# A change to a kernel

A Trainium2 kernel in raw Bass. Each change is traced through the code before it is run; then its result is given, and at the end why.

## The inputs

From the reference program:

~~~python
kernel_name = 'mk_flamingo_gated_d1_seqx_r2_d42bd2'
~~~

The reference program's inputs, by name, type and shape:

~~~text
x: float32 [8, 224, 512]
ctx_1024: float32 [8, 750, 512]
g_xattn: float32 [1]
g_ffn: float32 [1]
L0_xattn_Wq: float32 [512, 512]
L0_xattn_Wkv: float32 [512, 1024]
L0_xattn_Wout: float32 [512, 512]
L0_xattn_gm: float32 [512]
L0_xattn_bm: float32 [512]
L0_xattn_gl: float32 [512]
L0_xattn_bl: float32 [512]
L0_ffn_W_fc: float32 [2048, 512]
L0_ffn_W_proj: float32 [512, 2048]
~~~

## The kernel

This version passes the check below. Parts that the changes do not touch are left out, as marked.

~~~python
from contextlib import ExitStack
import concourse.bass as bass
from concourse import mybir
F32 = mybir.dt.float32
F32R = mybir.dt.float32r
BF16 = mybir.dt.bfloat16
ALU = mybir.AluOpType
ACT = mybir.ActivationFunctionType
AX = mybir.AxisListType
RMAX = bass.bass_isa.ReduceOp.max
P = 128
EPS = 1e-5
LOWEST = -3.0e38
BETA = 0.9
THRESHOLD = 1.0
STEPS = 5
def flamingo_block(nc, x, ctx_in, g_xattn, g_ffn, Wq, Wkv, Wout, gm, bm, gl, bl, WfcT, WprojT, out):
    B, L, D = x.shape
    T = ctx_in.shape[1]
    F = WfcT.shape[1]
    DH = 64
    HEADS = D // DH
    DC = D // P
    LT = L // 2
    CTX_TILES = 6
    CT = T // CTX_TILES
    TILES = CTX_TILES + 2
    KEYS = T + L
    HALF = (KEYS // 2 + 1) // 2 * 2
    PAIRS = HEADS // 2
    QSCALE = float(DH) ** 0.5
    ROWS = [CT] * CTX_TILES + [LT] * 2
    AT = [t * CT for t in range(CTX_TILES)] + [T, T + LT]
    BANKS = TILES // 2
    PASSES = ((0, 0), (0, 1), (1, 0))
    TG = 512
    GROUPS = -(-B * L // TG)
    LAST_TG = B * L - (GROUPS - 1) * TG
    FC = F // P
# ... lines 40 to 43 left out
    x1_dram = nc.dram_tensor("x1_scratch", (B * L, D), F32, kind="Internal").ap()
    keep = ExitStack()
    with keep:
        def sb(stack, name, shape, dt=F32):
            return stack.enter_context(nc.sbuf_tensor(name, shape, dt))
        def sem(name):
            return keep.enter_context(nc.semaphore(name))
# ... lines 51 to 54 left out
        gate = sb(keep, "gate", [P, 2])
# ... lines 56 to 61 left out
        score = keep.enter_context(nc.psum_tensor("score", [P, BANKS, 512], F32))
        work = [keep.enter_context(nc.psum_tensor(f"work{i}", [P, 512], F32)) for i in range(3)]
        heads_out = keep.enter_context(nc.psum_tensor("heads_out", [P, 512], F32))
# ... lines 65 to 78 left out
        on32 = sb(a, "on32", [P, L])
# ... lines 80 to 84 left out
        zt = sb(bb, "zt", [P, 4, D])
# ... lines 86 to 89 left out
        relu = sb(bb, "relu", [P, 2, TG])
        h32 = sb(bb, "h32", [P, 2, TG])
        fin = sb(bb, "fin", [P, 4, D])
# ... lines 93 to 95 left out
        EARLY = 8
        SLOTS = 8
        PIECES = [("up", j) for j in range(EARLY)]
# ... lines 99 to 102 left out
        WITH = [range(EARLY + 2 * j, min(EARLY + 2 * j + 2, len(PIECES))) for j in range(FC)]
# ... lines 104 to 109 left out
        def tiles_of(last):
            return (LAST_TG if last else TG) // P
        def fin_of(last):
            return zt[:, 4 - LAST_TG // P:, :] if last else fin[:, :, :]
# ... lines 114 to 119 left out
        def up_bank(g, j):
            return score[:, DC - 1, :] if isinstance(g, int) and (g, j) == (0, 1) else work[j % 2]
# ... lines 122 to 162 left out
        ohi_done = sem("ohi_done")
        o_done = sem("o_done")
# ... lines 165 to 172 left out
        fin_in = sem("fin_in")
# ... lines 174 to 182 left out
        up_mm = sem("up_mm")
        relu_done = sem("relu_done")
        h_done = sem("h_done")
        h_hi = sem("h_hi")
        h_lo = sem("h_lo")
        down_mm = sem("down_mm")
        y_mm = sem("y_mm")
        y_done = sem("y_done")
        lif = sem("lif")
        spk_done = sem("spk_done")
        spkT_mm = sem("spkT_mm")
        fin_done = sem("fin_done")
        fin_out = sem("fin_out")
        block = keep.enter_context(nc.Block())
        def tile_src(b, t):
            if t < CTX_TILES:
                return ctx_in[b, AT[t]:AT[t] + CT, :]
            return x[b, (t - CTX_TILES) * LT:(t - CTX_TILES + 1) * LT, :]
        NA = B
        staged = [vals[:, (i % 2) * DC:(i % 2 + 1) * DC, :] for i in range(4)]
        LIF_OPS = 24
        @block.sync
        def _(sp):
            def load_tile(b, t):
                sp.dma_start(xin[0:ROWS[t], t, :], tile_src(b, t)).then_inc(x_in[t], 16)
            def load_residual(b, i):
                sp.dma_start(xres[0:LT, i, :], x[b, i * LT:(i + 1) * LT, :]).then_inc(res_in[i], 16)
            def refill(b):
                for t in range(TILES):
                    sp.wait_ge(tr_done, b * TILES + (t + 1))
                    load_tile(b + 1, t)
            def residual(b, last):
                for i in range(2):
                    sp.wait_ge(x1_done, b * 2 + (i + 1))
                    rows = x1_dram.rearrange("(b i r) d -> b i r d", b=B, i=2)[b, i]
                    sp.dma_start(rows, xres[0:LT, i, :]).then_inc(x1_out[i], 16)
                    sp.wait_ge(x1_out[i], b * 16 + 16)
                    if not last:
                        load_residual(b + 1, i)
            def load_weight(i, w, at):
                sp.dma_start(at, w.rearrange("(k p) n -> p k n", p=P)).then_inc(w_in[i], 16)
            def load_affine(i, *vectors):
                for j, v in enumerate(vectors):
                    sp.dma_start(affine[:, 2 * i + j, :], v.partition_broadcast(P)).then_inc(affine_in[i], 16)
            for t in range(4):
                load_tile(0, t)
# ... lines 229 to 233 left out
            load_weight(1, Wq, staged[1])
            sp.wait_ge(w_lo[0], 1)
            load_weight(2, Wkv[:, D:2 * D], staged[2])
            sp.wait_ge(w_lo[1], 1)
            load_weight(3, Wout, staged[3])
            sp.dma_start(gate_in[:, 0:1], g_xattn).then_inc(small_in, 16)
            sp.dma_start(gate_in[:, 1:2], g_ffn).then_inc(small_in, 16)
            for i in range(2):
                load_residual(0, i)
            refill(0)
            with sp.Fori(1, NA - 1) as b:
                refill(b)
                residual(b - 1, False)
            residual(NA - 2, False)
            def load_z(g, last):
                sp.dma_start(zt[:, 0:tiles_of(last), :], group_rows(x1_dram, g, last)).then_inc(zt_in, 16)
            def load_fin(g, last):
                sp.dma_start(fin_of(last), group_rows(x1_dram, g, last)).then_inc(last_fin_in if last else fin_in, 16)
            def store_fin(g, last):
                for i in range(tiles_of(last)):
                    sp.wait_ge(fin_done, g * 4 + (i + 1))
                    rows = out_flat.rearrange("(t r) d -> t r d", r=P)[g * 4 + i]
                    sp.dma_start(rows, fin_of(last)[:, i, :]).then_inc(fin_out, 16)
            def group(g, next_last):
                sp.wait_ge(zt_mm, g * 4 + 4)
                load_z(g + 1, next_last)
                store_fin(g - 1, False)
                sp.wait_ge(fin_out, g * 64)
                load_fin(g, False)
            def load_piece(n):
                kind, j = PIECES[n]
                if n >= SLOTS:
                    sp.wait_ge(fw_lo, n - SLOTS + 1)
                if kind == "up":
                    sp.dma_start(stage(n).rearrange("p (k f) -> p k f", k=DC),
                                 WfcT.rearrange("(k p) (j f) -> j p k f", p=P, f=P)[j]).then_inc(fw_in[n % SLOTS], 16)
                else:
                    sp.dma_start(stage(n), WprojT[j * P:(j + 1) * P, :]).then_inc(fw_in[n % SLOTS], 16)
            sp.wait_ge(tr_done, NA * TILES)
            load_z(0, False)
            sp.wait_ge(kq_mm, NA * 12)
            sp.wait_ge(v_mm, NA * TILES)
            for n in range(SLOTS - 1):
                load_piece(n)
            sp.wait_ge(s_mm, NA * HEADS * BANKS)
            load_piece(SLOTS - 1)
            for n in range(SLOTS, SLOTS + EARLY):
# ... lines 281 to 283 left out
            for n in range(SLOTS + EARLY, len(PIECES)):
                load_piece(n)
            sp.wait_ge(zt_mm, 4)
            load_z(1, False)
            with sp.Fori(1, GROUPS - 2) as g:
# ... lines 289 to 295 left out
        def _(pe):
# ... lines 297 to 321 left out
            def keys_queries(b, c, us=range(3)):
                cols = slice(c * P, (c + 1) * P)
                for u in us:
                    if c == 0:
                        pe.wait_ge(xlo_done, b * TILES + (6 if u == 0 else 8))
                    elif c == 1:
                        pe.wait_ge(kq_done, b * 12 + 3)
                        if u > 0:
                            pe.wait_ge(x1_done, b * 2)
                    elif c == 2:
                        pe.wait_ge(v_done, b * TILES + (6 + u))
                    else:
                        pe.wait_ge(kq_done, b * 12 + (7 + u))
                    bank = work[((25, 0, 11, 14)[c] + u) % 3]
                    if u < 2:
                        lo, hi = (0, HALF) if u == 0 else (HALF, KEYS)
                        mm = product(bank[:, 0:hi - lo], lambda i, k: wk[:, i, k, cols],
                                     lambda i, k: xT[:, i, k, lo:hi], DC)
                    else:
                        mm = product(bank[:, 0:L], lambda i, k: wq[:, i, k, cols],
                                     lambda i, k: xT[:, i, k, T:KEYS], DC)
                    mm.then_inc(kq_mm, 1)
            def values(b, t):
                if t == 0:
                    pe.wait_ge(w_lo[2], 1)
                if t < 3:
                    pe.wait_ge(kq_done, b * 12 + (4 + t))
                else:
                    pe.wait_ge(v_done, b * TILES + (t - 2))
                product(work[t % 3][0:ROWS[t], :], lambda i, k: xT[:, i, k, AT[t]:AT[t] + ROWS[t]],
                        lambda i, k: wv[:, i, k, :], DC).then_inc(v_mm, 1)
            def scores(b, h):
                s, e = h // 2 % 2, h % 2
                pe.wait_ge(q_both, b * 8 + (2 * (h // 2) + 2))
                for t in range(TILES):
                    if t % 2 == 0:
                        pe.wait_ge(s_copied, (b * HEADS + h) * BANKS - (BANKS - 1 - t // 2 if h else 0))
                    for j in range(2):
                        mm = pe.matmul(score[0:ROWS[t], t // 2, t % 2 * L:(t % 2 + 1) * L],
                                       kst[:, s, e, AT[t]:AT[t] + ROWS[t]], qst[:, s, j, e, :],
                                       start=(j == 0), stop=(j == 1))
                    if t % 2:
                        mm.then_inc(s_mm, 1)
            def attend(b, p):
                pe.wait_ge(v_done, b * TILES + TILES)
                pe.wait_ge(o_done, b * PAIRS + p)
                pe.wait_ge(exp_done, b * HEADS + (2 * p + 2))
                for t in range(TILES):
                    for e in range(2):
                        h = 2 * p + e
                        pe.matmul(heads_out[e * DH:(e + 1) * DH, 0:L], vals[0:ROWS[t], t, h * DH:(h + 1) * DH],
                                  probs[0:ROWS[t], h % 4, t * L:(t + 1) * L],
                                  start=(t == 0), stop=(t == TILES - 1))
                pe.wait_ge(dsum_done, b * (HEADS - 2) + (2, 4, 5, 6)[p])
                if p >= 2:
                    pe.wait_ge(dve_dsum_done, b * 2 + (p - 1))
                for e in range(2):
                    mm = pe.matmul(heads_out[e * DH:(e + 1) * DH, L:2 * L], ones[0:CT, :],
                                   dsum[0:CT, (2 * p + e) % 4, :], start=True, stop=True)
                mm.then_inc(pv_done, 1)
            def out_projection(b, pairs, last):
                if pairs[0] == 0:
                    pe.wait_ge(w_lo[3], 1)
                pe.wait_ge(o_done, b * PAIRS + pairs[-1] + 1)
                for i in range(2):
                    if pairs[0] == 0:
                        if last:
                            pe.wait_ge(z_lo, 4)
                        else:
                            pe.wait_ge(kq_done, b * 12 + (13 + i))
                    for p in pairs:
                        for n, (m, k) in enumerate(PASSES):
                            mm = pe.matmul(work[(28 + i) % 3][0:LT, :], oT[:, m, p, i * LT:(i + 1) * LT],
                                           wo[:, k, p, :], start=(p == 0 and n == 0),
                                           stop=(p == PAIRS - 1 and n == 2))
                    if pairs[-1] == PAIRS - 1:
                        mm.then_inc(wo_mm, 1)
# ... lines 399 to 404 left out
            def up(g, j, last):
                n = LAST_TG if last else TG
                if j < 2:
                    pe.wait_ge(relu_done, g * FC)
                else:
                    pe.wait_ge(relu_done, g * FC + (j - 1))
                pe.wait_ge(fw_lo, PIECES.index(("up", j)) + 1)
                product(up_bank(g, j)[:, 0:n], lambda i, k: wf[:, i, j, k * P:(k + 1) * P],
                        lambda i, k: zT[:, i, k, 0:n], DC).then_inc(up_mm, 1)
            def batch(b, last):
                def ahead(*ts):
                    for t in ts:
                        if not last:
                            transposes(b + 1, t, False)
                        elif t < 4:
                            if t < 3:
                                pe.wait_ge(kq_done, NA * 12 - 2 + t)
                            else:
                                pe.wait_ge(z_lo, t - 2)
                            group_transpose(0, t)
                keys_queries(b, 1, (1, 2))
                values(b, 0)
                values(b, 1)
                scores(b, 2)
                values(b, 2)
                scores(b, 3)
                for t in range(3, TILES):
                    values(b, t)
                keys_queries(b, 2)
                attend(b, 0)
                scores(b, 4)
                scores(b, 5)
                keys_queries(b, 3)
                ahead(0)
                attend(b, 1)
                ahead(1, 2)
                scores(b, 6)
                ahead(3)
                scores(b, 7)
                ahead(4, 5)
                attend(b, 2)
                ahead(6, 7)
                if not last:
                    keys_queries(b + 1, 0)
                else:
                    pe.wait_ge(z_lo, 4)
                    up(0, 0, False)
                out_projection(b, range(PAIRS - 1), last)
                if not last:
                    scores(b + 1, 0)
                attend(b, 3)
                if not last:
                    keys_queries(b + 1, 1, (0,))
                else:
                    pe.wait_ge(s_copied, NA * HEADS * BANKS)
                    up(0, 1, False)
                out_projection(b, range(PAIRS - 1, PAIRS), last)
                if not last:
                    scores(b + 1, 1)
            pe.wait_ge(ident_ready, 4)
            pe.wait_ge(const_ready, 1)
            for t in range(TILES):
                transposes(0, t, True)
            pe.wait_ge(w_lo[0], 1)
            pe.wait_ge(w_lo[1], 1)
            keys_queries(0, 0)
            scores(0, 0)
            scores(0, 1)
            keys_queries(0, 1, (0,))
            with pe.Fori(0, NA - 1) as b:
                batch(b, False)
            batch(NA - 1, True)
            def group_transposes(g, last, first):
                for i in range(tiles_of(last)):
                    if i >= 2:
                        pe.wait_ge(z_lo, g * 4 + (i - 1))
                    elif not first:
                        pe.wait_ge(fin_done, g * 4 - 4)
                    group_transpose(g, i)
            def down(g, j, last):
                n_tok = LAST_TG if last else TG
                pe.wait_ge(h_lo, g * FC + (j + 1))
                if j == 0:
                    pe.wait_ge(y_done, g * DC)
                pe.wait_ge(fw_lo, PIECES.index(("down", j)) + 1)
                for d in range(DC):
                    for n, (w, a_) in enumerate(PASSES):
                        mm = pe.matmul(score[:, d, 0:n_tok], wp[:, w, j, d * P:(d + 1) * P],
                                       hT[:, j % 3, a_, 0:n_tok],
                                       start=(j == 0 and n == 0), stop=(j == FC - 1 and n == 2))
                    if j == FC - 1:
                        mm.then_inc(y_mm, 1)
                    elif d == DC - 1:
                        mm.then_inc(down_mm, 1)
            def spikes_back(g, tiles, last):
                n_tok = LAST_TG if last else TG
                pe.wait_ge(spk_done, g * 2 + 2)
                for i in tiles:
                    if i >= 2:
                        pe.wait_ge(fin_done, g * 4 + (i - 1))
                    elif last:
                        pe.wait_ge(fin_done, g * 4 - 2 + i + 1)
                    bank = (work[2], heads_out)[i % 2][:, 0:D // 2].bitcast(BF16)
                    for k in range(DC):
                        mm = pe.transpose(bank[:, k * P:(k + 1) * P],
                                          spikes[:, k * n_tok + i * P:k * n_tok + (i + 1) * P], ident_b[:, :])
                    mm.then_inc(spkT_mm, 1)
            def group(g, first, next_last):
                pe.wait_ge(z_lo, g * 4 + 4)
                for j in range(FC):
                    if first and j == 2:
                        pe.wait_ge(relu_done, 2)
                    if first and j == 3:
                        pe.wait_ge(x1_done, NA * 2 - 1)
                    if not first or j > 1:
                        up(g, j, False)
                    if j >= 2:
                        down(g, j - 2, False)
                    if not first and j in (13, 14):
                        spikes_back(g - 1, (0, 1) if j == 13 else (2, 3), False)
                if first:
                    pe.wait_ge(x1_done, NA * 2)
                group_transposes(g + 1, next_last, first)
                down(g, FC - 2, False)
                down(g, FC - 1, False)
            def last_group(g):
                pe.wait_ge(z_lo, g * 4 + LAST_TG // P)
                for j in range(FC):
                    up(g, j, True)
                    if j >= 2:
                        down(g, j - 2, True)
                down(g, FC - 2, True)
                down(g, FC - 1, True)
                spikes_back(g - 1, range(4), False)
                spikes_back(g, range(LAST_TG // P), True)
            group(0, True, False)
            with pe.Fori(1, GROUPS - 2) as g:
                group(g, False, False)
            group(GROUPS - 2, False, True)
            last_group(GROUPS - 1)
        @block.scalar
        def _(act):
            def copy_scores(b, h, first=False):
                if h >= 2:
                    act.wait_ge(pv_done, b * PAIRS + h // 2 - 1)
                elif not first:
                    act.wait_ge(pv_done, b * PAIRS - 1)
                for k in range(BANKS):
                    act.wait_ge(s_mm, (b * HEADS + h) * BANKS + (k + 1))
                    r = ROWS[2 * k]
                    act.activation(probs[0:r, h % 4, 2 * k * L:(2 * k + 2) * L], score[0:r, k, 0:2 * L],
                                   ACT.Copy).then_inc(s_copied, 1)
            def exponentials(b, h):
                act.wait_ge(sub_done, (b * HEADS + h) * 2 + 2)
                act.activation(probs[0:CT, h % 4, 0:CTX_TILES * L], probs[0:CT, h % 4, 0:CTX_TILES * L], ACT.Exp)
                act.activation(probs[0:LT, h % 4, CTX_TILES * L:], probs[0:LT, h % 4, CTX_TILES * L:],
                               ACT.Exp).then_inc(exp_done, 1)
            def kq_hi_parts(b, c, *us):
                s = c % 2
                if c == 1:
                    act.wait_ge(s_mm, b * HEADS * BANKS)
                elif c >= 2:
                    act.wait_ge(s_mm, b * HEADS * BANKS + (2 * c - 2) * BANKS)
                for u in us:
                    act.wait_ge(kq_mm, b * 12 + (3 * c + u + 1))
                    bank = work[((25, 0, 11, 14)[c] + u) % 3]
                    for e in range(2):
                        rows = slice(e * DH, (e + 1) * DH)
                        if u < 2:
                            lo, hi = (0, HALF) if u == 0 else (HALF, KEYS)
                            act.activation(kst[rows, s, e, lo:hi], bank[rows, 0:hi - lo],
                                           ACT.Copy).then_inc(kq_hi, 1)
                        else:
                            act.activation(qst[0:DH, s, 0, e, :], bank[rows, 0:L], ACT.Copy, scale=QSCALE)
                            act.activation(qst[DH:P, s, 0, e, :], bank[rows, 0:L], ACT.Copy,
                                           scale=QSCALE).then_inc(kq_hi, 1)
# ... lines 581 to 588 left out
            def scale_tiles(b, *ts):
                act.wait_ge(rstd_done, b * 2 + (ts[0] // 4 + 1))
                for t in ts:
                    act.wait_ge(gain_done, b * TILES + (t + 1))
                    r = ROWS[t]
                    act.activation(xin[0:r, t, :], xin[0:r, t, :], ACT.Copy,
                                   scale=rstd[0:r, t:t + 1]).then_inc(scaled, 1)
            def copy_values(b, *ts):
                act.wait_ge(pv_done, b * PAIRS)
                if ts[0] == 0:
                    act.wait_ge(w_lo[2], 1)
                    act.wait_ge(w_lo[3], 1)
                for t in ts:
                    act.wait_ge(v_mm, b * TILES + (t + 1))
                    act.activation(vals[0:ROWS[t], t, :], work[t % 3][0:ROWS[t], :], ACT.Copy).then_inc(v_done, 1)
            def hi_tile(b, t):
                if t == 0:
                    act.wait_ge(kq_mm, b * 12)
                act.wait_ge(tr_done, b * TILES + (t + 1))
                act.activation(xT[:, 0, :, AT[t]:AT[t] + ROWS[t]],
                               work[(t + 2) % 3][:, :].rearrange("p (k r) -> p k r", k=DC)[:, :, 0:ROWS[t]],
                               ACT.Copy).then_inc(xhi_done, 1)
            def group_hi(g, *tiles):
                for i in tiles:
                    act.wait_ge(zt_mm, g * 4 + (i + 1))
                    act.activation(zT[:, 0, :, i * P:(i + 1) * P],
                                   z_bank(g, i)[:, :].rearrange("p (k r) -> p k r", k=DC),
                                   ACT.Copy).then_inc(z_hi, 1)
            def split_weights(*pieces):
                for n in pieces:
                    act.wait_ge(fw_in[n % SLOTS], 16 * (n // SLOTS + 1))
                    act.activation(piece(n, 0), stage(n), ACT.Copy).then_inc(fw_hi, 1)
            def batch(b, last):
                def ahead(*ts):
                    for t in ts:
                        if not last:
                            hi_tile(b + 1, t)
                        elif t < 4:
                            group_hi(0, t)
                exponentials(b, 0)
                kq_hi_parts(b, 1, 1, 2)
                q_lo_copies(b, 1)
                copy_values(b, 0, 1)
                copy_scores(b, 2)
                exponentials(b, 1)
                copy_values(b, 2)
                copy_scores(b, 3)
                copy_values(b, 3, 4)
                if not last:
                    scale_tiles(b + 1, 0, 1)
                copy_values(b, 5)
                exponentials(b, 2)
                copy_values(b, 6)
                exponentials(b, 3)
                copy_values(b, 7)
                if not last:
                    scale_tiles(b + 1, 2, 3)
# ... lines 646 to 665 left out
                ahead(6, 7)
                if not last:
                    kq_hi_parts(b + 1, 0, 0, 1, 2)
                    q_lo_copies(b + 1, 0)
                    exponentials(b, 6)
                    exponentials(b, 7)
                    copy_scores(b + 1, 0)
                    kq_hi_parts(b + 1, 1, 0)
                    copy_scores(b + 1, 1)
                else:
                    split_weights(1)
                    exponentials(b, 6)
                    split_weights(*range(2, EARLY - 4))
                    exponentials(b, 7)
                    split_weights(*range(EARLY - 4, EARLY))
            def split_hi(i, w):
                act.wait_ge(w_in[i], 16)
                act.activation(w[:, 0], staged[i], ACT.Copy).then_inc(w_hi, 1)
            scale_tiles(0, 0, 1, 2, 3)
            split_hi(0, wk)
# ... lines 686 to 693 left out
                hi_tile(0, t)
            split_hi(2, wv)
            kq_hi_parts(0, 0, 0, 1, 2)
            q_lo_copies(0, 0)
            act.wait_ge(pad_ready, 2)
            copy_scores(0, 0, True)
            split_hi(3, wo)
            copy_scores(0, 1, True)
            kq_hi_parts(0, 1, 0)
            act.wait_ge(small_in, 32)
            act.activation(gate[:, :], gate_in[:, :], ACT.Tanh).then_inc(gate_half, 1)
            with act.Fori(0, NA - 1) as b:
                batch(b, False)
            batch(NA - 1, True)
            def group(g, first, last, next_last):
                n_tok = LAST_TG if last else TG
                for j in range(FC):
                    act.wait_ge(up_mm, g * FC + (j + 1))
                    if j < 2:
                        act.wait_ge(h_done, g * FC)
                    else:
                        act.wait_ge(h_done, g * FC + (j - 1))
                    act.activation(relu[:, j % 2, 0:n_tok], up_bank(g, j)[:, 0:n_tok], ACT.Relu).then_inc(relu_done, 1)
                    act.wait_ge(h_done, g * FC + (j + 1))
                    if first and j == 0:
                        act.wait_ge(wo_mm, NA * 2)
                    if j < 3:
                        act.wait_ge(y_mm, g * DC)
                    else:
                        act.wait_ge(down_mm, g * (FC - 1) + (j - 2))
                    act.activation(hT[:, j % 3, 0, 0:n_tok], h32[:, j % 2, 0:n_tok], ACT.Copy).then_inc(h_hi, 1)
                    if first:
                        split_weights(*WITH[j])
                if not last:
                    group_hi(g + 1, *range(tiles_of(next_last)))
                act.wait_ge(spk_done, g * 2)
                act.wait_ge(fw_lo, len(PIECES))
                for d in range(DC):
                    act.wait_ge(y_mm, g * DC + (d + 1))
                    act.activation(neuron[:, d * n_tok:(d + 1) * n_tok], score[:, d, 0:n_tok],
                                   ACT.Copy).then_inc(y_done, 1)
            act.wait_ge(pv_done, NA * PAIRS)
            group(0, True, False, False)
            with act.Fori(1, GROUPS - 2) as g:
                group(g, False, False, False)
            group(GROUPS - 2, False, False, True)
            group(GROUPS - 1, False, True, False)
        @block.vector
        def _(dve):
            def scale_max(b, h):
                dve.wait_ge(s_copied, (b * HEADS + h + 1) * BANKS)
                dve.wait_ge(maxb_done, b * HEADS + max(h - 1, 0))
                dve.tensor_reduce(mx[0:CT, h % 2, :],
                                  probs[0:CT, h % 4, :].rearrange("p (t l) -> p l t", t=TILES),
                                  AX.X, ALU.max).then_inc(max_done, 1)
            def subtract(b, h):
                dve.wait_ge(maxb_done, b * HEADS + (h + 1))
                for r, lo, n in ((CT, 0, CTX_TILES), (LT, CTX_TILES, 2)):
                    v = probs[0:r, h % 4, lo * L:(lo + n) * L].rearrange("p (t l) -> p t l", t=n)
                    dve.tensor_tensor(v, v, mxb[0:r, h % 2:h % 2 + 1, :].to_broadcast([r, n, L]),
                                      ALU.subtract).then_inc(sub_done, 1)
            def kq_lo_parts(b, c, us=range(3)):
                s = c % 2
                for u in us:
                    bank = work[((25, 0, 11, 14)[c] + u) % 3]
                    for e in range(2):
                        rows = slice(e * DH, (e + 1) * DH)
                        other = slice((1 - e) * DH, (2 - e) * DH)
                        dve.wait_ge(kq_hi, (b * 12 + (3 * c + u)) * 2 + (e + 1))
                        if u < 2:
                            lo, hi = (0, HALF) if u == 0 else (HALF, KEYS)
                            ins = dve.tensor_tensor(kst[other, s, e, lo:hi], bank[rows, 0:hi - lo],
                                                    kst[rows, s, e, lo:hi].bitcast(F32), ALU.subtract)
                        else:
                            ins = dve.scalar_tensor_tensor(qst[rows, s, 1, e, :], bank[rows, 0:L], QSCALE,
                                                           qst[rows, s, 0, e, :].bitcast(F32),
                                                           ALU.mult, ALU.subtract)
                    ins.then_inc(kq_done, 1)
            def normalise(b, p):
                dve.wait_ge(pv_done, b * PAIRS + (p + 1))
                n = b * PAIRS + p
                dve.reciprocal(on32[:, :], heads_out[:, L:2 * L]).then_inc(rden_done, 1)
                dve.wait_ge(rden_done, n + 1)
                dve.tensor_tensor(on32[:, :], heads_out[:, 0:L], on32[:, :], ALU.mult).then_inc(on_done, 1)
                dve.wait_ge(on_done, n + 1)
                dve.wait_ge(wo_mm, b * 2)
                dve.tensor_copy(oT[:, 0, p, :], on32[:, :]).then_inc(ohi_done, 1)
                dve.wait_ge(ohi_done, n + 1)
                dve.tensor_tensor(oT[:, 1, p, :], on32[:, :], oT[:, 0, p, :].bitcast(F32),
                                  ALU.subtract).then_inc(o_done, 1)
# ... lines 784 to 841 left out
            def split_weights(*pieces):
                for n in pieces:
                    dve.wait_ge(fw_hi, n + 1)
                    dve.tensor_tensor(piece(n, 1), stage(n), piece(n, 0).bitcast(F32),
                                      ALU.subtract).then_inc(fw_lo, 1)
            def denominators(b, h):
                n = b * 4 + (h - 5)
                total = dsum[:, h % 4, :]
                tile = lambda t: probs[0:LT, h % 4, t * L:(t + 1) * L]
                dve.wait_ge(exp_done, b * HEADS + (h + 1))
                dve.tensor_reduce(total[0:CT, :], probs[0:CT, h % 4, 0:CTX_TILES * L].rearrange(
                    "p (t l) -> p l t", t=CTX_TILES), AX.X, ALU.add).then_inc(dve_dchain, 1)
                dve.wait_ge(dve_dchain, n + 1)
                dve.tensor_tensor(total[0:LT, :], total[0:LT, :], tile(CTX_TILES), ALU.add).then_inc(dve_dchain, 1)
                dve.wait_ge(dve_dchain, n + 2)
                dve.tensor_tensor(total[0:LT, :], total[0:LT, :], tile(CTX_TILES + 1),
                                  ALU.add).then_inc(dve_dsum_done, 1)
            def batch(b, last):
                def ahead(*ts):
                    for t in ts:
                        if not last:
                            lo_tile(b + 1, t)
                        elif t < 4:
                            group_lo(0, t)
# ... lines 866 to 890 left out
                kq_lo_parts(b, 3, (0,))
                subtract(b, 4)
                kq_lo_parts(b, 3, (1, 2))
                subtract(b, 5)
                ahead(0)
                normalise(b, 1)
                ahead(1, 2)
                scale_max(b, 6)
                ahead(3)
                denominators(b, 5)
                ahead(4, 5)
                if last:
                    split_weights(0)
                scale_max(b, 7)
                ahead(6, 7)
                if last:
                    subtract(b, 6)
                normalise(b, 2)
                if not last:
                    kq_lo_parts(b + 1, 0, (0, 1))
                    subtract(b, 6)
                    kq_lo_parts(b + 1, 0, (2,))
                subtract(b, 7)
                if last:
                    split_weights(*range(1, 4))
                denominators(b, 7)
                if not last:
                    scale_max(b + 1, 0)
                else:
                    split_weights(*range(4, EARLY))
                normalise(b, 3)
                if not last:
                    kq_lo_parts(b + 1, 1, (0,))
                gated_residual(b)
            def first_offset(*ts):
                for t in ts:
                    r, v = ROWS[t], 1 if t < CTX_TILES else 3
                    dve.wait_ge(scaled, t + 1)
                    dve.tensor_tensor(xin[0:r, t, :], xin[0:r, t, :], affine[0:r, v, :],
                                      ALU.add).then_inc(ln_first, 1)
            def split_lo(i, w):
                dve.wait_ge(w_hi, i + 1)
                dve.tensor_tensor(w[:, 1], staged[i], w[:, 0].bitcast(F32), ALU.subtract).then_inc(w_lo[i], 1)
            dve.memset(ones[:, :], 1.0).then_inc(const_ready, 1)
            dve.memset(halfneg[:, :], -0.5).then_inc(const_ready, 1)
# ... lines 936 to 958 left out
            dve.wait_ge(gate_half, 1)
            dve.tensor_scalar(gate[:, 1:2], gate[:, 1:2], 1.0 / STEPS, None, ALU.mult).then_inc(gate_ready, 1)
            with dve.Fori(0, NA - 1) as b:
                batch(b, False)
            batch(NA - 1, True)
            def neuron_op(g, n, last):
                half, k = n // 13, n % 13
                width = DC * (LAST_TG if last else TG) // 2
                y, _, cur, nxt = (neuron[:, i * width:(i + 1) * width] for i in (half, 1, 2, 3))
                s = spikes[:, half * width:(half + 1) * width]
                if n == 0:
                    dve.wait_ge(spkT_mm, g * 4)
                if k == 0:
                    dve.wait_ge(y_done, g * DC + (DC // 2 if half == 0 else DC))
# ... lines 973 to 988 left out
            def finish(g, tiles, last):
                if last:
                    dve.wait_ge(last_fin_in, 16)
                else:
                    dve.wait_ge(fin_in, g * 16 + 16)
                for i in tiles:
                    dve.wait_ge(spkT_mm, g * 4 + (i + 1))
                    bank = (work[2], heads_out)[i % 2][:, 0:D // 2].bitcast(BF16)
                    rows = fin_of(last)[:, i, :]
                    dve.scalar_tensor_tensor(rows, bank, gate[:, 1:2], rows, ALU.mult, ALU.add).then_inc(fin_done, 1)
            def h_lo_part(g, j, last):
                n_tok = LAST_TG if last else TG
                dve.wait_ge(h_hi, g * FC + (j + 1))
                dve.tensor_tensor(hT[:, j % 3, 1, 0:n_tok], h32[:, j % 2, 0:n_tok],
                                  hT[:, j % 3, 0, 0:n_tok].bitcast(F32), ALU.subtract).then_inc(h_lo, 1)
            def group(g, first, next_last):
                for j in range(FC):
                    h_lo_part(g, j, False)
                    if first:
                        split_weights(*WITH[j])
                    elif j < 12:
                        for n in range(26 * j // 12, 26 * (j + 1) // 12):
                            neuron_op(g - 1, n, False)
                    elif j in (13, 14):
                        finish(g - 1, (0, 1) if j == 13 else (2, 3), False)
                    if j == 12:
                        group_statistics(g + 1, next_last)
                    if j == 13:
                        group_centre(g + 1, next_last)
                group_lo(g + 1, *range(tiles_of(next_last)))
            def last_group(g):
                for j in range(FC):
                    h_lo_part(g, j, True)
                    for n in range(26 * j // FC, 26 * (j + 1) // FC):
                        neuron_op(g - 1, n, False)
                finish(g - 1, range(4), False)
                for n in range(26):
                    neuron_op(g, n, True)
                finish(g, range(LAST_TG // P), True)
            group(0, True, False)
            with dve.Fori(1, GROUPS - 2) as g:
                group(g, False, False)
            group(GROUPS - 2, False, True)
            last_group(GROUPS - 1)
        @block.gpsimd
        def _(pool):
            def all_max(b, h, first=False):
                pool.wait_ge(max_done, b * HEADS + (h + 1))
                if h > 0:
                    pool.wait_ge(sub_done, (b * HEADS + h - 1) * 2)
                elif not first:
                    pool.wait_ge(sub_done, (b * HEADS - 1) * 2)
                pool.tensor_tensor(tick[:, 1 + h % 2:2 + h % 2], halfneg[:, 0:1], halfneg[:, 0:1], ALU.mult)
                pool.partition_all_reduce(mxb[:, h % 2, :], mx[:, h % 2, :], P, RMAX).then_inc(maxb_done, 1)
            def denominators(b, h):
                total = dsum[:, h % 4, :]
                tile = lambda t: probs[0:ROWS[t], h % 4, t * L:(t + 1) * L]
                n = (b * (HEADS - 2) + min(h, 5)) * (TILES - 2)
                pool.wait_ge(exp_done, b * HEADS + (h + 1))
                pool.tensor_tensor(total[0:CT, :], tile(0), tile(1), ALU.add).then_inc(dchain, 1)
                for t in range(2, TILES):
                    pool.wait_ge(dchain, n + (t - 1))
                    pool.tensor_tensor(total[0:ROWS[t], :], total[0:ROWS[t], :], tile(t),
                                       ALU.add).then_inc(dchain if t < TILES - 1 else dsum_done, 1)
            def inverse_root(ready, n, done, lo, hi):
                pool.wait_ge(ready, n)
                pool.tensor_tensor(rstd[:, lo:hi], ve[:, lo:hi], halfneg[:, lo:hi], ALU.pow).then_inc(done, 1)
            def layer_norm_root(b, go):
                inverse_root(ve_done, b * 3 + (1 if go == 0 else 3), rstd_done, 4 * go, 4 * go + 4)
            def offset(b, *ts):
                for t in ts:
                    r, v = ROWS[t], 1 if t < CTX_TILES else 3
                    pool.wait_ge(scaled, b * TILES + (t + 1))
                    pool.tensor_tensor(xin[0:r, t, :], xin[0:r, t, :], affine[0:r, v, :],
                                       ALU.add).then_inc(ln_done, 1)
            def batch(b, last):
# ... lines 1065 to 1090 left out
                if not last:
                    all_max(b + 1, 0)
            pool.memset(ident[:, :], 0.0).then_inc(ident_ready, 1)
            pool.memset(ident_b[:, :], 0.0).then_inc(ident_ready, 1)
            pool.wait_ge(ident_ready, 2)
            for m in (ident, ident_b):
                pool.affine_select(out=m[:, :], in_=m[:, :], compare_op=ALU.not_equal, fill=1.0, base=0,
                                   pattern=[[-1, P]], channel_multiplier=1).then_inc(ident_ready, 1)
            pool.wait_ge(const_ready, 3)
            layer_norm_root(0, 0)
            pool.wait_ge(affine_in[0], 32)
            offset(0, 0, 1)
            layer_norm_root(0, 1)
            offset(0, 2, 3)
            pool.wait_ge(w_hi, 2)
            pool.tensor_tensor(wq[:, 1], staged[1], wq[:, 0].bitcast(F32), ALU.subtract).then_inc(w_lo[1], 1)
            all_max(0, 0, True)
            pool.wait_ge(w_hi, 4)
            pool.tensor_tensor(wo[:, 1], staged[3], wo[:, 0].bitcast(F32), ALU.subtract).then_inc(w_lo[3], 1)
            with pool.Fori(0, NA - 1) as b:
                batch(b, False)
            batch(NA - 1, True)
            def squares(g, j, last):
                n_tok = LAST_TG if last else TG
                pool.wait_ge(relu_done, g * FC + (j + 1))
                pool.wait_ge(h_lo, g * FC + max(j - 1, 0))
                pool.tensor_tensor(h32[:, j % 2, 0:n_tok], relu[:, j % 2, 0:n_tok], relu[:, j % 2, 0:n_tok],
                                   ALU.mult).then_inc(h_done, 1)
            def group(g, last):
                for j in range(FC):
                    squares(g, j, last)
                    if not last and j == FC - 3:
                        inverse_root(g_ve, g + 2, g_rstd, 0, 4)
            with pool.Fori(0, GROUPS - 1) as g:
                group(g, False)
            group(GROUPS - 1, True)
_ORDER = ["x", "ctx_1024", "g_xattn", "g_ffn", "L0_xattn_Wq", "L0_xattn_Wkv", "L0_xattn_Wout", "L0_xattn_gm",
          "L0_xattn_bm", "L0_xattn_gl", "L0_xattn_bl", "L0_ffn_W_fc", "L0_ffn_W_proj"]
def kernel(**inputs):
    import numpy as np
    import concourse.bacc as bacc
    from concourse import mybir as mb
    from concourse.bass_utils import run_bass_kernel_spmd
    def laid_out(name):
        a = np.asarray(inputs[name])
        if name in ("g_xattn", "g_ffn"):
# ... lines 1137 to 1142 left out
    for name in _ORDER:
        a = laid_out(name)
        arrays[f"in_{name}"] = a
        args.append(nc.dram_tensor(f"in_{name}", a.shape, mb.dt.from_np(a.dtype), kind="ExternalInput").ap())
    shape = np.asarray(inputs["x"]).shape
    args.append(nc.dram_tensor("out", shape, mb.dt.float32, kind="ExternalOutput").ap())
# ... lines 1149 to 1152 left out
~~~

## The check

Each version is built for the chip and then run in the instruction-level simulator with its race detector on. The run must end, and the outputs must be finite and agree with the reference within bounds. A version can fail by a data race, a semaphore race, a deadlock, NaN or inf, wrong values, a read of memory that it has not written, or a refusal by the build. The simulator fills memory that was never written with NaN and refuses most reads of bytes that still belong to an earlier tile. The race detector takes semaphore waits and drains, with what follows from them, as order. Queue order serves between TensorE's matmuls and transposes, except in the row-tile case below; on another engine it does not order a compute instruction's write after an earlier compute instruction's read, whatever the distance. It also counts as data races, when nothing orders them, two engines on one PSUM bank and 32-partition quadrant, reads included; two matmuls from different row tiles of one tiling mode into one bank and quadrant; and two Pool instructions in which different Q7 cores both read or both write the same 16 partitions, the cores being counted from each operand's start partition. A wait on an engine's compute instruction covers its earlier compute instructions. Most reads of SBUF or PSUM bytes last written under another tensor's name are refused, padding included.

## Change 1, to the kernel above

~~~diff
--- before.py
+++ after.py
@@ -191,7 +191,9 @@
         lif = sem("lif")
         spk_done = sem("spk_done")
         spkT_mm = sem("spkT_mm")
+        fin_scaled = sem("fin_scaled")
         fin_done = sem("fin_done")
+        last_fin_done = sem("last_fin_done")
         fin_out = sem("fin_out")
         block = keep.enter_context(nc.Block())
         def tile_src(b, t):
@@ -251,7 +253,10 @@
                 sp.dma_start(fin_of(last), group_rows(x1_dram, g, last)).then_inc(last_fin_in if last else fin_in, 16)
             def store_fin(g, last):
                 for i in range(tiles_of(last)):
-                    sp.wait_ge(fin_done, g * 4 + (i + 1))
+                    if last:
+                        sp.wait_ge(last_fin_done, i + 1)
+                    else:
+                        sp.wait_ge(fin_done, g * 4 + (i + 1))
                     rows = out_flat.rearrange("(t r) d -> t r d", r=P)[g * 4 + i]
                     sp.dma_start(rows, fin_of(last)[:, i, :]).then_inc(fin_out, 16)
             def group(g, next_last):
@@ -423,12 +428,12 @@
                                 pe.wait_ge(z_lo, t - 2)
                             group_transpose(0, t)
                 keys_queries(b, 1, (1, 2))
-                values(b, 0)
                 values(b, 1)
+                values(b, 2)
                 scores(b, 2)
-                values(b, 2)
+                values(b, 3)
                 scores(b, 3)
-                for t in range(3, TILES):
+                for t in range(4, TILES):
                     values(b, t)
                 keys_queries(b, 2)
                 attend(b, 0)
@@ -442,25 +447,27 @@
                 ahead(3)
                 scores(b, 7)
                 ahead(4, 5)
-                attend(b, 2)
-                ahead(6, 7)
-                if not last:
+                if not last:
+                    attend(b, 2)
+                    ahead(6, 7)
                     keys_queries(b + 1, 0)
+                    out_projection(b, range(PAIRS - 1), last)
+                    scores(b + 1, 0)
+                    keys_queries(b + 1, 1, (0,))
+                    attend(b, 3)
+                    scores(b + 1, 1)
+                    out_projection(b, range(PAIRS - 1, PAIRS), last)
+                    values(b + 1, 0)
                 else:
                     pe.wait_ge(z_lo, 4)
                     up(0, 0, False)
-                out_projection(b, range(PAIRS - 1), last)
-                if not last:
-                    scores(b + 1, 0)
-                attend(b, 3)
-                if not last:
-                    keys_queries(b + 1, 1, (0,))
-                else:
+                    attend(b, 2)
+                    out_projection(b, range(PAIRS - 2), last)
+                    out_projection(b, range(PAIRS - 2, PAIRS - 1), last)
+                    attend(b, 3)
                     pe.wait_ge(s_copied, NA * HEADS * BANKS)
                     up(0, 1, False)
-                out_projection(b, range(PAIRS - 1, PAIRS), last)
-                if not last:
-                    scores(b + 1, 1)
+                    out_projection(b, range(PAIRS - 1, PAIRS), last)
             pe.wait_ge(ident_ready, 4)
             pe.wait_ge(const_ready, 1)
             for t in range(TILES):
@@ -471,6 +478,7 @@
             scores(0, 0)
             scores(0, 1)
             keys_queries(0, 1, (0,))
+            values(0, 0)
             with pe.Fori(0, NA - 1) as b:
                 batch(b, False)
             batch(NA - 1, True)
@@ -496,14 +504,11 @@
                         mm.then_inc(y_mm, 1)
                     elif d == DC - 1:
                         mm.then_inc(down_mm, 1)
-            def spikes_back(g, tiles, last):
-                n_tok = LAST_TG if last else TG
+            def spikes_back(g, tiles, n_tok, read=None):
                 pe.wait_ge(spk_done, g * 2 + 2)
                 for i in tiles:
-                    if i >= 2:
-                        pe.wait_ge(fin_done, g * 4 + (i - 1))
-                    elif last:
-                        pe.wait_ge(fin_done, g * 4 - 2 + i + 1)
+                    if read:
+                        read(i)
                     bank = (work[2], heads_out)[i % 2][:, 0:D // 2].bitcast(BF16)
                     for k in range(DC):
                         mm = pe.transpose(bank[:, k * P:(k + 1) * P],
@@ -521,7 +526,10 @@
                     if j >= 2:
                         down(g, j - 2, False)
                     if not first and j in (13, 14):
-                        spikes_back(g - 1, (0, 1) if j == 13 else (2, 3), False)
+                        if j == 13:
+                            spikes_back(g - 1, (0, 1), TG)
+                        else:
+                            spikes_back(g - 1, (2, 3), TG, lambda i: pe.wait_ge(fin_done, g * 4 + (i - 5)))
                 if first:
                     pe.wait_ge(x1_done, NA * 2)
                 group_transposes(g + 1, next_last, first)
@@ -535,8 +543,9 @@
                         down(g, j - 2, True)
                 down(g, FC - 2, True)
                 down(g, FC - 1, True)
-                spikes_back(g - 1, range(4), False)
-                spikes_back(g, range(LAST_TG // P), True)
+                spikes_back(g - 1, (0, 1), TG)
+                spikes_back(g - 1, (2, 3), TG, lambda i: pe.wait_ge(fin_scaled, i - 1))
+                spikes_back(g, range(LAST_TG // P), LAST_TG, lambda i: pe.wait_ge(fin_scaled, i + 3))
             group(0, True, False)
             with pe.Fori(1, GROUPS - 2) as g:
                 group(g, False, False)
@@ -628,12 +637,12 @@
                 exponentials(b, 0)
                 kq_hi_parts(b, 1, 1, 2)
                 q_lo_copies(b, 1)
-                copy_values(b, 0, 1)
+                copy_values(b, 1, 2)
                 copy_scores(b, 2)
                 exponentials(b, 1)
-                copy_values(b, 2)
+                copy_values(b, 3)
                 copy_scores(b, 3)
-                copy_values(b, 3, 4)
+                copy_values(b, 4)
                 if not last:
                     scale_tiles(b + 1, 0, 1)
                 copy_values(b, 5)
@@ -672,6 +681,7 @@
                     copy_scores(b + 1, 0)
                     kq_hi_parts(b + 1, 1, 0)
                     copy_scores(b + 1, 1)
+                    copy_values(b + 1, 0)
                 else:
                     split_weights(1)
                     exponentials(b, 6)
@@ -700,6 +710,7 @@
             split_hi(3, wo)
             copy_scores(0, 1, True)
             kq_hi_parts(0, 1, 0)
+            copy_values(0, 0)
             act.wait_ge(small_in, 32)
             act.activation(gate[:, :], gate_in[:, :], ACT.Tanh).then_inc(gate_half, 1)
             with act.Fori(0, NA - 1) as b:
@@ -708,12 +719,14 @@
             def group(g, first, last, next_last):
                 n_tok = LAST_TG if last else TG
                 for j in range(FC):
-                    act.wait_ge(up_mm, g * FC + (j + 1))
-                    if j < 2:
-                        act.wait_ge(h_done, g * FC)
-                    else:
-                        act.wait_ge(h_done, g * FC + (j - 1))
-                    act.activation(relu[:, j % 2, 0:n_tok], up_bank(g, j)[:, 0:n_tok], ACT.Relu).then_inc(relu_done, 1)
+                    for i in (((0, 1) if j == 0 else ()) if first and j < 2 else (j,)):
+                        act.wait_ge(up_mm, g * FC + (i + 1))
+                        if i < 2:
+                            act.wait_ge(h_done, g * FC)
+                        else:
+                            act.wait_ge(h_done, g * FC + (i - 1))
+                        act.activation(relu[:, i % 2, 0:n_tok], up_bank(g, i)[:, 0:n_tok],
+                                       ACT.Relu).then_inc(relu_done, 1)
                     act.wait_ge(h_done, g * FC + (j + 1))
                     if first and j == 0:
                         act.wait_ge(wo_mm, NA * 2)
@@ -738,6 +751,12 @@
                 group(g, False, False, False)
             group(GROUPS - 2, False, False, True)
             group(GROUPS - 1, False, True, False)
+            for i in range(4):
+                act.wait_ge(spkT_mm, (GROUPS - 2) * 4 + (i + 1))
+                if i >= 2:
+                    act.wait_ge(fin_done, (GROUPS - 2) * 4 + (i - 1))
+                act.activation(zt[:, i % 2, :], (work[2], heads_out)[i % 2][:, 0:D // 2].bitcast(BF16), ACT.Copy,
+                               scale=gate[:, 1:2]).then_inc(fin_scaled, 1)
         @block.vector
         def _(dve):
             def scale_max(b, h):
@@ -897,30 +916,33 @@
                 ahead(1, 2)
                 scale_max(b, 6)
                 ahead(3)
-                denominators(b, 5)
-                ahead(4, 5)
-                if last:
+                if not last:
+                    denominators(b, 5)
+                    ahead(4, 5)
+                    scale_max(b, 7)
+                else:
                     split_weights(0)
-                scale_max(b, 7)
+                    scale_max(b, 7)
+                    denominators(b, 5)
                 ahead(6, 7)
-                if last:
-                    subtract(b, 6)
-                normalise(b, 2)
-                if not last:
+                if not last:
+                    normalise(b, 2)
                     kq_lo_parts(b + 1, 0, (0, 1))
                     subtract(b, 6)
                     kq_lo_parts(b + 1, 0, (2,))
-                subtract(b, 7)
-                if last:
+                    subtract(b, 7)
+                else:
+                    subtract(b, 6)
+                    subtract(b, 7)
+                    normalise(b, 2)
                     split_weights(*range(1, 4))
                 denominators(b, 7)
                 if not last:
+                    kq_lo_parts(b + 1, 1, (0,))
                     scale_max(b + 1, 0)
                 else:
                     split_weights(*range(4, EARLY))
                 normalise(b, 3)
-                if not last:
-                    kq_lo_parts(b + 1, 1, (0,))
                 gated_residual(b)
             def first_offset(*ts):
                 for t in ts:
@@ -995,7 +1017,8 @@
                     dve.wait_ge(spkT_mm, g * 4 + (i + 1))
                     bank = (work[2], heads_out)[i % 2][:, 0:D // 2].bitcast(BF16)
                     rows = fin_of(last)[:, i, :]
-                    dve.scalar_tensor_tensor(rows, bank, gate[:, 1:2], rows, ALU.mult, ALU.add).then_inc(fin_done, 1)
+                    dve.scalar_tensor_tensor(rows, bank, gate[:, 1:2], rows, ALU.mult,
+                                             ALU.add).then_inc(last_fin_done if last else fin_done, 1)
             def h_lo_part(g, j, last):
                 n_tok = LAST_TG if last else TG
                 dve.wait_ge(h_hi, g * FC + (j + 1))
@@ -1019,9 +1042,9 @@
             def last_group(g):
                 for j in range(FC):
                     h_lo_part(g, j, True)
-                    for n in range(26 * j // FC, 26 * (j + 1) // FC):
-                        neuron_op(g - 1, n, False)
-                finish(g - 1, range(4), False)
+                    if j < FC - 1:
+                        for n in range(26 * j // (FC - 1), 26 * (j + 1) // (FC - 1)):
+                            neuron_op(g - 1, n, False)
                 for n in range(26):
                     neuron_op(g, n, True)
                 finish(g, range(LAST_TG // P), True)
@@ -1121,9 +1144,15 @@
                     squares(g, j, last)
                     if not last and j == FC - 3:
                         inverse_root(g_ve, g + 2, g_rstd, 0, 4)
+            pool.wait_ge(o_done, NA * PAIRS)
             with pool.Fori(0, GROUPS - 1) as g:
                 group(g, False)
             group(GROUPS - 1, True)
+            for i in range(4):
+                if i == 0:
+                    pool.wait_ge(fin_in, (GROUPS - 2) * 16 + 16)
+                pool.wait_ge(fin_scaled, i + 1)
+                pool.tensor_tensor(fin[:, i, :], zt[:, i % 2, :], fin[:, i, :], ALU.add).then_inc(fin_done, 1)
 _ORDER = ["x", "ctx_1024", "g_xattn", "g_ffn", "L0_xattn_Wq", "L0_xattn_Wkv", "L0_xattn_Wout", "L0_xattn_gm",
           "L0_xattn_bm", "L0_xattn_gl", "L0_xattn_bl", "L0_ffn_W_fc", "L0_ffn_W_proj"]
 def kernel(**inputs):
~~~

### Trace

1. Hunks in order.
- Semaphores `fin_scaled` and `last_fin_done` are added.
- `store_fin` waits on `last_fin_done` for the last group.
- PE `batch`: `values(b, 0)` moves to the previous batch's end (work[0]). The tail is split into last and not-last forms, and `values(0, 0)` enters the prologue.
- `spikes_back` takes `n_tok` and a `read` callback. Banks are work[2] and heads_out.
- ACT: `copy_values` is regrouped, relu 0 and 1 of group 0 are issued together, and a new tail scales four tiles from PSUM into zt[:, 0:2].
- DVE: the batch tail is reordered, the last group's `finish(g - 1)` is dropped, and neuron ops are spread over FC-1 trips.
- Pool: an `o_done` wait, and a tail that adds zt into fin.

2. Values order. PE issues v tiles 0, then 1, 2, 3, and so on; ACT copies them in the same order, so `v_mm` b*8+t+1 still names tile t. `values(b+1, 0)` writes work[0] and waits `kq_done` (b+1)*12+4. The last user of work[0] is c=1,u=0 (bank (0+0)%3=0), whose DVE read gives exactly the 4th count. The open out_projection accumulators are work[28%3=1] and work[29%3=2], so they are untouched. `values(b, 3)` waits v_done b*8+1, given by `copy_values(b, 0)` at the end of the previous ACT batch. Tiles 1 and 2 wait kq_done +5 and +6. Closed.

3. Overwrite of vals: does `copy_values(b + 1, 0)` write vals[:, 0] while attend(b, 3) reads it? It waits `pv_done` (b+1)*4, which attend(b, 3) raises. For b=0 it waits w_lo[2] and w_lo[3], covering both staged halves. Could the prologue hang? ACT copies before it does Tanh, and DVE later waits `gate_half`. The copy needs kq_done 4 and w_lo[2]. DVE's setup lines are partly omitted, but the printed end is the gate wait and the `tensor_scalar` on `gate`, followed by Fori. The steady batch hands c=1,u=0 over from the previous batch's end, so that part belongs before this point. w_lo[3] comes from Pool after `w_hi` 4, and ACT's `split_hi(3, wo)` precedes. No cycle on the printed lines.

4. Non-last tail, searched for a cycle.
- PE: attend 2, kq(b+1,0), out_projection pairs 0-2, scores(b+1,0), kq(b+1,1,u0), attend 3, scores(b+1,1), out_projection 3, values.
- DVE: normalise 2, kq_lo c0 with subtract 6 and 7, denominators 7, kq_lo c1 u0, scale_max(b+1,0), normalise 3.
- ACT: kq_hi c0, exp 6, 7, copy_scores(b+1,0), kq_hi c1 u0, copy_scores(b+1,1), copy_values.
- attend 3 needs exp 8 and dve_dsum 2, both ahead of anything that waits on attend 3.
- kq_lo c1 needs ACT after copy_scores(b+1,0), which needs pv_done (b+1)*4-1 (attend 2). PE's scores need only normalise 2 and q_both.
- normalise 3 then needs attend 3.

The order is acyclic. ACT's copy_scores(b+1,1) overwrites probs[1], last used by h=5 in attend 2; its pv_done wait covers that. kst slot 1 was last read by scores 6 and 7; the `s_mm` (b+1)*32 wait covers them.

5. Last batch. PE waits z_lo 4 and fw_lo 1 before attend 2. DVE does ahead(3), then `split_weights(0)`, before anything that needs attend 2. ACT's split of piece 0 is in omitted lines, but `split_weights(1)` is printed after it and ahead of exp 6. attend 2 needs dve_dsum 1, from denominators(5), now before subtract 6. subtract 7 needs all_max 7, whose printed needs are max_done 8 and subtract 5. No wait in that chain needs normalise 2. The two early out_projections use pairs 0-1 and then 2; `start` is tied to p==0 and z_lo 4 is already met. up(0,0) is in work[0], while up(0,1) is in score bank 3 after all s_copied. Closed.

6. Relu pair in group 0. At j=0 ACT waits up_mm 1 and 2; PE issues both before the last out_projection, so the later `wo_mm` wait cannot block them. At j=1 the tuple is empty and the counts remain one per tile. The suspicion is aliasing: relu[:, 1] used to follow the `wo_mm` wait and now follows only pv_done and up_mm 2. Can it overlay on32 or oT while normalise(b, 3) runs? on32 is in stack `a`, relu and h32 in `bb`. Pool's h32 writes also lost this implied order, and the new `pool.wait_ge(o_done, NA * PAIRS)` gives normalise 3 back to h32. The neighbouring declarations are omitted, so relu[:, 1]'s exact bytes cannot be formed. It stays a residual risk.

7. New tail, by count. Let G=GROUPS. PE sends tiles 0 and 1 of G-2 after spk_done (G-2)*2+2; that DVE count follows the finish of G-3 and the `group_lo` of G-1, so the banks are free. Tile 2 waits fin_scaled 1 and tile 3 waits 2: ACT has read work[2] and heads_out. Last-group tiles 0 and 1 wait 3 and 4. With three last tiles the wait would be 5, which never arrives. LAST_TG is not numeric here; the old `g * 4 - 2 + i + 1` together with i%2 staging fits at most two. ACT i=2 waits fin_done (G-2)*4+1, so Pool has finished with zt[:, 0]. Pool i waits fin_scaled i+1 and fin_in (G-2)*16+16. No wait closes a ring: DVE's neuron ops of G-1 need spkT_mm (G-1)*4, which needs only fin_scaled 2.

8. zt bytes: ACT writes zt[:, 0:2]; the last residual sits in zt[:, 4-n:], which for n≤2 is disjoint. Earlier readers of zt[:, 0:2] are the last group's statistics, `group_centre` and transposes. ACT's group_hi waited zt_mm, and z came from DVE before that. The name is the same, and each half is written before Pool reads it.

9. Does `fin_done` now have two incrementing engines ambiguously? DVE's final count is (G-2)*4. Pool's first follows fin_scaled 1, from spkT_mm (G-2)*4+1, from spk_done of G-2, which DVE raises after its last `finish` instruction. The increments are therefore ordered, and each wait value belongs to one of them. `last_fin_done` is DVE's alone.

10. Legality and data. ACT reads PSUM bf16 at an aligned start, which the Trainium skill's PSUM page allows, and writes SBUF fp32 with a [P,1] scale. gate[:, 1:2] was rescaled by DVE long before spk_done, so the spkT_mm wait covers it. Pool touches only SBUF. The multiply and the add are now two instructions, on the same operands.

11. In the steady group, `g * 4 + (i - 5)` equals the old (g-1)*4+(i-1). Neuron ops in the last group: 26*15//15=26, so all are issued by j=14. spk_done (G-1)*2 for ACT's y copies is reachable, because DVE's j=15 h_lo_part needs only ACT's h_hi, which comes before that wait. Closed.

12. Forecast: no fault is found on the printed lines. The riskiest new access is ACT's early write of relu[:, 1] over recycled bytes. For attention reads it is held by `act.wait_ge(pv_done, NA * PAIRS)`; the rest depends on unseen layout. Next is the two-engine fin_done, closed by the spk_done chain. A pass is expected; a data race is the main alternative.

Verdict before the run: it passes the check (chance of passing: 77 in 100).

### Result

The version passed the check.

## Why change 1 passed

A near version failed with a data race:

~~~text
RaceCondition: Single-core race (core 0)
WRITE(h32) without proper synchronization with prior op READ(on32) which is DVE instruction #908, but this WRITE is only synchronized with DVE instructions through #900.
Prior Instruction I-5510 : DVE TensorTensor wait:S[ohi_done]>=32 out=[dt.float32r@oT_set+1568:[[1792, 128], [1, 224]]] in=[dt.float32@on32_set:[[224, 128], [1, 224]], dt.float32@oT_set+672:[[1792, 128], [1, 224]]] op=AluOpType.subtract  update:S[o_done]++1
[cut]
~~~

From that version to this one:

~~~diff
--- before.py
+++ after.py
@@ -1145,4 +1145,5 @@
                     if not last and j == FC - 3:
                         inverse_root(g_ve, g + 2, g_rstd, 0, 4)
+            pool.wait_ge(o_done, NA * PAIRS)
             with pool.Fori(0, GROUPS - 1) as g:
                 group(g, False)
~~~

The weakest place is the reuse of `on32`'s bytes by `h32`. The parent protected the second half indirectly. ACT's `act.wait_ge(wo_mm, NA * 2)` stood before the relu for j=1. The last `out_projection` waits for `o_done`, so `relu_done` 2 carried the end of `normalise(b, 3)` to Pool's write of `h32[:, 1]`. The change issues relu 0 and 1 together, before that wait. `relu_done` 2 then proves only `pv_done`, `up_mm` and what precedes them. Pool can square while DVE still reads `on32`.

The near version lacks `pool.wait_ge(o_done, NA * PAIRS)`, and the detector names exactly this: WRITE(h32) against READ(on32) by DVE #908, with order only through #900. The prior instruction waits `ohi_done`>=32 and writes `oT` at 1568 = 7*224, which is part 1 of pair 3: the final subtract of `normalise`. It raises `o_done` to 32 = `NA * PAIRS` itself, so the added wait covers every `on32` read. That the racing write is the j=1 one is likely, since the message gives no offset and the declarations' neighbours are left out.

The deciding rule comes from the check and its message: memory reused by another engine needs a semaphore path from its last reader.

On a chip. No chip run of this version is shown, and a pass in the simulator leaves that open.

The trace in hindsight. Step 6 decided it: it saw that "Pool's h32 writes also lost this implied order" and named the `o_done` wait. Step 12 then ranked `relu[:, 1]` as riskiest, while the near run broke on `h32`; the pass settles the `relu` layout doubt for the simulator.

Step 4 is false in "PE's scores need only normalise 2 and q_both": `scores(b + 1, 0)` also waits `s_copied` (b+1)*32, and the `out_projection` before it waits `kq_done` b*12+13 and +14. Both are met without `attend(b, 3)`, so no cycle follows.

Step 7's doubt over three last tiles closes: 32/4 gives NA=8, L=224, so 1792 tokens, GROUPS 4, LAST_TG 256, two tiles. Its ground, that the old `g * 4 - 2 + i + 1` fits at most two, is false: that wait served only i<2, and the old `if i >= 2` branch handled later tiles. Steps 3, 5, 6 and 11 leaned on left-out setup, the split of piece 0, layout, and FC=16.

To carry over. When an instruction is hoisted above a semaphore wait, list the other engines that received order through its increment, and check each buffer they write over recycled bytes for a new path from the last reader.
